# Reordering the one-hot transposes, their PSUM copies, the list copy and the message wait in the attention edge loop, on TensorE and ScalarE

A Trainium2 kernel in raw Bass, reviewed for correctness before it was run.

## The reference

~~~python
import numpy as np
import jax
import jax.numpy as jnp
def _softmax(x, axis=-1):
    return jax.nn.softmax(x, axis=axis)
def _gelu(x):
    return jax.nn.gelu(x, approximate=True)
def _silu(x):
    return jax.nn.silu(x)
def _sigmoid(x):
    return jax.nn.sigmoid(x)
def _layernorm(x, axis=-1, eps=1e-05):
    m = jnp.mean(x, axis=axis, keepdims=True)
    v = jnp.var(x, axis=axis, keepdims=True)
    return (x - m) / jnp.sqrt(v + eps)
def _scatter_add(tgt, idx, src, axis=0):
    return tgt.at[idx].add(src)
def _segment_sum(src, seg, n):
    return jax.ops.segment_sum(src, seg, n)
kernel_name = 'mk_gnn_resnorm_d2_gnn_r8_02f851'
def setup_inputs(seed: int=0):
    np.random.seed(seed)
    _w = jnp.asarray
    def _rec_inputs():
        import jax
        import jax.numpy as jnp
        _gk = jax.random.key(seed)
        x = -8.776e-05 + 1 * jax.random.normal(jax.random.fold_in(_gk, 1), (6250, 128), jnp.float32)
        _s = jax.random.randint(jax.random.fold_in(_gk, 2), (100000,), 0, 6250, jnp.int32)
        _d = jax.random.randint(jax.random.fold_in(_gk, 3), (100000,), 0, 6250, jnp.int32)
        _loop = jnp.arange(6250, dtype=jnp.int32)
        src = jnp.concatenate([_s, _d, _loop])
        dst = jnp.concatenate([_d, _s, _loop])
        _o = jnp.argsort(dst, stable=True)
        src = src[_o]
        dst = dst[_o]
        edge_type_4 = jax.random.randint(jax.random.fold_in(_gk, 12), (206250,), 0, 4, jnp.int32)
        node_type_3 = jax.random.randint(jax.random.fold_in(_gk, 13), (6250,), 0, 3, jnp.int32)
        return (x, src, dst, edge_type_4, node_type_3)
    x, src, dst, edge_type_4, node_type_3 = _rec_inputs()
    def _L0_gnn_setup():
        import jax, jax.numpy as jnp
        import numpy as np
        import math
        N, E, D, T, R, H = (5000, 80000, 128, 3, 4, 8)
        DK = D // H
        def _hgt_forward(node_inp, node_type, edge_index, edge_type, Wk, bk, Wq, bq, Wv, bv, Wa, ba, rel_pri, rel_att, rel_msg, skip, ln_g, ln_b):
            n = node_inp.shape[0]
            out_dim = Wk.shape[2]
            n_heads, d_k = (rel_att.shape[1], rel_att.shape[2])
            sqrt_dk = math.sqrt(d_k)
            rng = jnp.arange(n)
            def type_proj(W, b):
                all_t = jnp.einsum('ni,tio->tno', node_inp, W) + b[:, None, :]
                return all_t[node_type, rng]
            k = type_proj(Wk, bk)
            q = type_proj(Wq, bq)
            v = type_proj(Wv, bv)
            src, dst = (edge_index[0], edge_index[1])
            q_e = q[dst].reshape(-1, n_heads, d_k)
            k_e = k[src].reshape(-1, n_heads, d_k)
            v_e = v[src].reshape(-1, n_heads, d_k)
            k_rot = jnp.zeros_like(k_e)
            msg = jnp.zeros_like(v_e)
            n_rel = rel_att.shape[0]
            for r in range(n_rel):
                m = (edge_type == r)[:, None, None]
                k_rot = k_rot + jnp.where(m, jnp.einsum('ehd,hdf->ehf', k_e, rel_att[r]), 0.0)
                msg = msg + jnp.where(m, jnp.einsum('ehd,hdf->ehf', v_e, rel_msg[r]), 0.0)
            att = (q_e * k_rot).sum(-1) * rel_pri[edge_type] / sqrt_dk
            seg_max = jax.ops.segment_max(att, dst, num_segments=n)
            seg_max = jnp.where(jnp.isfinite(seg_max), seg_max, 0.0)
            ex = jnp.exp(att - seg_max[dst])
            denom = jax.ops.segment_sum(ex, dst, num_segments=n)[dst] + 1e-16
            alpha = ex / denom
            out_e = (msg * alpha[:, :, None]).reshape(-1, out_dim)
            aggr = jax.ops.segment_sum(out_e, dst, num_segments=n)
            h = jax.nn.gelu(aggr, approximate=False)
            trans_all = jnp.einsum('no,top->tnp', h, Wa) + ba[:, None, :]
            trans = trans_all[node_type, rng]
            a = jax.nn.sigmoid(skip)[node_type][:, None]
            res = trans * a + node_inp * (1.0 - a)
            mu = res.mean(-1, keepdims=True)
            var = ((res - mu) ** 2).mean(-1, keepdims=True)
            normed = (res - mu) * jax.lax.rsqrt(var + 1e-05)
            return normed * ln_g[node_type] + ln_b[node_type]
        key = jax.random.key(seed)
        ks = jax.random.split(key, 16)
        glorot = lambda k, shape, fan: jax.random.normal(k, shape, jnp.float32) * math.sqrt(2.0 / fan)
        inp = {'node_inp': jax.random.normal(ks[0], (N, D), jnp.float32), 'node_type': jax.random.randint(ks[1], (N,), 0, T), 'edge_index': jax.random.randint(ks[2], (2, E), 0, N), 'edge_type': jax.random.randint(ks[3], (E,), 0, R), 'Wk': glorot(ks[4], (T, D, D), 2 * D), 'bk': jnp.zeros((T, D), jnp.float32), 'Wq': glorot(ks[5], (T, D, D), 2 * D), 'bq': jnp.zeros((T, D), jnp.float32), 'Wv': glorot(ks[6], (T, D, D), 2 * D), 'bv': jnp.zeros((T, D), jnp.float32), 'Wa': glorot(ks[7], (T, D, D), 2 * D), 'ba': jnp.zeros((T, D), jnp.float32), 'rel_pri': jnp.ones((R, H), jnp.float32), 'rel_att': glorot(ks[8], (R, H, DK, DK), 2 * DK), 'rel_msg': glorot(ks[9], (R, H, DK, DK), 2 * DK), 'skip': jnp.ones((T,), jnp.float32), 'ln_g': jnp.ones((T, D), jnp.float32), 'ln_b': jnp.zeros((T, D), jnp.float32)}
        return inp
    _L0_gnn_all = _L0_gnn_setup()
    _L0_gnn_in = {k: v for k, v in _L0_gnn_all.items() if k in ('Wk', 'bk', 'Wq', 'bq', 'Wv', 'bv', 'Wa', 'ba', 'rel_pri', 'rel_att', 'rel_msg', 'skip', 'ln_g', 'ln_b')}
    del _L0_gnn_all
    def _L1_gnn_setup():
        import jax, jax.numpy as jnp
        import numpy as np
        BN_EPS = 1e-05
        def _batchnorm(h, gamma, beta):
            mean = jnp.mean(h, axis=0)
            var = jnp.mean(jnp.square(h - mean), axis=0)
            return (h - mean) * jax.lax.rsqrt(var + BN_EPS) * gamma + beta
        key = jax.random.key(seed)
        ks = jax.random.split(key, 8)
        N, E, D, H = (12500, 200000, 128, 128)
        x = jax.random.normal(ks[0], (N, D), dtype=jnp.float32)
        edge_index = jax.random.randint(ks[1], (2, E), 0, N, dtype=jnp.int64)
        s = 1.0 / np.sqrt(D)
        return {'x': x, 'edge_index': edge_index, 'eps': jnp.zeros((), dtype=jnp.float32), 'W1': jax.random.uniform(ks[2], (D, H), jnp.float32, -s, s), 'b1': jax.random.uniform(ks[3], (H,), jnp.float32, -s, s), 'g1': jnp.ones((H,), jnp.float32), 'be1': jnp.zeros((H,), jnp.float32), 'W2': jax.random.uniform(ks[4], (H, H), jnp.float32, -s, s), 'b2': jax.random.uniform(ks[5], (H,), jnp.float32, -s, s), 'g2': jnp.ones((H,), jnp.float32), 'be2': jnp.zeros((H,), jnp.float32)}
    _L1_gnn_all = _L1_gnn_setup()
    _L1_gnn_in = {k: v for k, v in _L1_gnn_all.items() if k in ('eps', 'W1', 'b1', 'g1', 'be1', 'W2', 'b2', 'g2', 'be2')}
    del _L1_gnn_all
    return {'x': x, 'src': src, 'dst': dst, 'edge_type_4': edge_type_4, 'node_type_3': node_type_3, 'L0_gnn_Wk': _L0_gnn_in['Wk'], 'L0_gnn_bk': _L0_gnn_in['bk'], 'L0_gnn_Wq': _L0_gnn_in['Wq'], 'L0_gnn_bq': _L0_gnn_in['bq'], 'L0_gnn_Wv': _L0_gnn_in['Wv'], 'L0_gnn_bv': _L0_gnn_in['bv'], 'L0_gnn_Wa': _L0_gnn_in['Wa'], 'L0_gnn_ba': _L0_gnn_in['ba'], 'L0_gnn_rel_pri': _L0_gnn_in['rel_pri'], 'L0_gnn_rel_att': _L0_gnn_in['rel_att'], 'L0_gnn_rel_msg': _L0_gnn_in['rel_msg'], 'L0_gnn_skip': _L0_gnn_in['skip'], 'L0_gnn_ln_g': _L0_gnn_in['ln_g'], 'L0_gnn_ln_b': _L0_gnn_in['ln_b'], 'L1_gnn_eps': _L1_gnn_in['eps'], 'L1_gnn_W1': _L1_gnn_in['W1'], 'L1_gnn_b1': _L1_gnn_in['b1'], 'L1_gnn_g1': _L1_gnn_in['g1'], 'L1_gnn_be1': _L1_gnn_in['be1'], 'L1_gnn_W2': _L1_gnn_in['W2'], 'L1_gnn_b2': _L1_gnn_in['b2'], 'L1_gnn_g2': _L1_gnn_in['g2'], 'L1_gnn_be2': _L1_gnn_in['be2']}
def reference(x, src, dst, edge_type_4, node_type_3, L0_gnn_Wk, L0_gnn_bk, L0_gnn_Wq, L0_gnn_bq, L0_gnn_Wv, L0_gnn_bv, L0_gnn_Wa, L0_gnn_ba, L0_gnn_rel_pri, L0_gnn_rel_att, L0_gnn_rel_msg, L0_gnn_skip, L0_gnn_ln_g, L0_gnn_ln_b, L1_gnn_eps, L1_gnn_W1, L1_gnn_b1, L1_gnn_g1, L1_gnn_be1, L1_gnn_W2, L1_gnn_b2, L1_gnn_g2, L1_gnn_be2):
    import jax
    import jax.numpy as jnp
    def _L0_gnn_ref(node_inp, node_type, edge_index, edge_type, Wk, bk, Wq, bq, Wv, bv, Wa, ba, rel_pri, rel_att, rel_msg, skip, ln_g, ln_b):
        import jax, jax.numpy as jnp
        import numpy as np
        import math
        N, E, D, T, R, H = (5000, 80000, 128, 3, 4, 8)
        DK = D // H
        def _hgt_forward(node_inp, node_type, edge_index, edge_type, Wk, bk, Wq, bq, Wv, bv, Wa, ba, rel_pri, rel_att, rel_msg, skip, ln_g, ln_b):
            n = node_inp.shape[0]
            out_dim = Wk.shape[2]
            n_heads, d_k = (rel_att.shape[1], rel_att.shape[2])
            sqrt_dk = math.sqrt(d_k)
            rng = jnp.arange(n)
            def type_proj(W, b):
                all_t = jnp.einsum('ni,tio->tno', node_inp, W) + b[:, None, :]
                return all_t[node_type, rng]
            k = type_proj(Wk, bk)
            q = type_proj(Wq, bq)
            v = type_proj(Wv, bv)
            src, dst = (edge_index[0], edge_index[1])
            q_e = q[dst].reshape(-1, n_heads, d_k)
            k_e = k[src].reshape(-1, n_heads, d_k)
            v_e = v[src].reshape(-1, n_heads, d_k)
            k_rot = jnp.zeros_like(k_e)
            msg = jnp.zeros_like(v_e)
            n_rel = rel_att.shape[0]
            for r in range(n_rel):
                m = (edge_type == r)[:, None, None]
                k_rot = k_rot + jnp.where(m, jnp.einsum('ehd,hdf->ehf', k_e, rel_att[r]), 0.0)
                msg = msg + jnp.where(m, jnp.einsum('ehd,hdf->ehf', v_e, rel_msg[r]), 0.0)
            att = (q_e * k_rot).sum(-1) * rel_pri[edge_type] / sqrt_dk
            seg_max = jax.ops.segment_max(att, dst, num_segments=n)
            seg_max = jnp.where(jnp.isfinite(seg_max), seg_max, 0.0)
            ex = jnp.exp(att - seg_max[dst])
            denom = jax.ops.segment_sum(ex, dst, num_segments=n)[dst] + 1e-16
            alpha = ex / denom
            out_e = (msg * alpha[:, :, None]).reshape(-1, out_dim)
            aggr = jax.ops.segment_sum(out_e, dst, num_segments=n)
            h = jax.nn.gelu(aggr, approximate=False)
            trans_all = jnp.einsum('no,top->tnp', h, Wa) + ba[:, None, :]
            trans = trans_all[node_type, rng]
            a = jax.nn.sigmoid(skip)[node_type][:, None]
            res = trans * a + node_inp * (1.0 - a)
            mu = res.mean(-1, keepdims=True)
            var = ((res - mu) ** 2).mean(-1, keepdims=True)
            normed = (res - mu) * jax.lax.rsqrt(var + 1e-05)
            return normed * ln_g[node_type] + ln_b[node_type]
        return _hgt_forward(node_inp, node_type, edge_index, edge_type, Wk, bk, Wq, bq, Wv, bv, Wa, ba, rel_pri, rel_att, rel_msg, skip, ln_g, ln_b)
    def _L1_gnn_ref(x, edge_index, eps, W1, b1, g1, be1, W2, b2, g2, be2):
        import jax, jax.numpy as jnp
        import numpy as np
        BN_EPS = 1e-05
        def _batchnorm(h, gamma, beta):
            mean = jnp.mean(h, axis=0)
            var = jnp.mean(jnp.square(h - mean), axis=0)
            return (h - mean) * jax.lax.rsqrt(var + BN_EPS) * gamma + beta
        N = x.shape[0]
        src, dst = (edge_index[0], edge_index[1])
        agg = jax.ops.segment_sum(x[src], dst, num_segments=N)
        h = (1.0 + eps) * x + agg
        h = jax.nn.relu(_batchnorm(h @ W1 + b1, g1, be1))
        h = jax.nn.relu(_batchnorm(h @ W2 + b2, g2, be2))
        return h + x
    edge_index = jnp.stack([src, dst])
    x = _layernorm(x + _L0_gnn_ref(x, node_type_3, edge_index, edge_type_4, L0_gnn_Wk, L0_gnn_bk, L0_gnn_Wq, L0_gnn_bq, L0_gnn_Wv, L0_gnn_bv, L0_gnn_Wa, L0_gnn_ba, L0_gnn_rel_pri, L0_gnn_rel_att, L0_gnn_rel_msg, L0_gnn_skip, L0_gnn_ln_g, L0_gnn_ln_b), axis=-1)
    x = _layernorm(x + _L1_gnn_ref(x, edge_index, L1_gnn_eps, L1_gnn_W1, L1_gnn_b1, L1_gnn_g1, L1_gnn_be1, L1_gnn_W2, L1_gnn_b2, L1_gnn_g2, L1_gnn_be2), axis=-1)
    return x
_drawn_inputs = setup_inputs
def setup_inputs(seed=0):
    import zlib
    import numpy as np
    out = dict(_drawn_inputs(seed))
    spreads = {'L0_gnn_bk': (0.0, 0.354),
     'L0_gnn_bq': (0.0, 0.327),
     'L0_gnn_bv': (0.0, 0.1),
     'L0_gnn_ba': (0.0, 0.1),
     'L0_gnn_rel_pri': (1.0, 0.2),
     'L0_gnn_skip': (1.0, 0.2),
     'L0_gnn_ln_g': (1.0, 0.2),
     'L0_gnn_ln_b': (0.0, 0.1),
     'L1_gnn_g1': (1.0, 0.2),
     'L1_gnn_be1': (0.0, 0.278),
     'L1_gnn_g2': (1.0, 0.2),
     'L1_gnn_be2': (0.0, 0.1)}
    factors = {'L1_gnn_b1': 8.0, 'L1_gnn_b2': 8.0}
    for name, (base, spread) in spreads.items():
        noise = np.random.default_rng([zlib.crc32(name.encode()), seed]).standard_normal(out[name].shape)
        drawn = base * np.exp(spread * noise) if base else spread * noise
        out[name] = jnp.asarray(drawn.astype(out[name].dtype))
    for name, factor in factors.items():
        out[name] = (out[name] * factor).astype(out[name].dtype)
    return out
~~~

## The kernel before

This version passed the check below.

Parts that the change does not touch are left out, as marked.

~~~python
from contextlib import ExitStack
import concourse.bass as bass
from concourse import mybir
F32 = mybir.dt.float32
BF16 = mybir.dt.bfloat16
I32 = mybir.dt.int32
ALU = mybir.AluOpType
ACT = mybir.ActivationFunctionType
AX = mybir.AxisListType
P = 128
HEADS = 8
DK = 16
RELS = 4
TYPES = 3
STEPS = 16
SLOTS = 4
BIG = 1.0e30
LN_EPS = 1e-5
BN_EPS = 1e-5
C_KVROW, C_KEY, C_FIRST, C_LAST, C_HEAD, C_HEADKEY, C_SRC = range(7)
REC = 7 * STEPS
M_EXP, M_MAX, M_KEY = P, P + HEADS, P + 2 * HEADS
SUMW = P + HEADS
ROWW = P + 2 * HEADS + 1
# ... lines 25 to 37 left out
def gnn_kernel(nc, x, src, dst, edge_type, node_type, Wk, bk, Wq, bq, Wv, bv, Wa, ba, rel_pri, rel_att,
               rel_msg, skip, ln_g, ln_b, eps, W1, b1, g1, be1, W2, b2, g2, be2, out):
    N = x.shape[0]
    E = src.shape[0]
    NB = -(-N // P)
    LASTN = N - (NB - 1) * P
    NT = -(-E // P)
    TAIL = NT * P - E
    SG = -(-(NT + NB - 1) // P)
    S = SG * P
    ROUNDS = S // STEPS
    ENTRIES = 2 * S
    LG = ENTRIES // P
    MERGES = 5
    MR = -(-(LG + NB - 1) // MERGES)
    PADNODE = NB * P - 1
    EC = 7
    assert NB % EC == 0 and NB % 2 == 1 and PADNODE >= N and TAIL > 0 and ROUNDS % SLOTS == 0
    NPAD = NB * P
    NCONST = 49
    FULLE = [d for d in range(64, 4000) if E % d == 0][0]
# ... lines 59 to 69 left out
    with ExitStack() as ctx:
        def sb(name, shape, dt=F32):
            return ctx.enter_context(nc.sbuf_tensor(name, shape, dt))[:, :]
        sems = {}
        def sem(name):
            if name not in sems:
                sems[name] = ctx.enter_context(nc.semaphore(name))
            return sems[name]
        bank = [ctx.enter_context(nc.psum_tensor(f"bank{i}", [P, 512], F32))[:, :] for i in range(8)]
        A2 = LG * ROWW
        A3 = A2 + NB * (SUMW + 1)
        AR = max(10 * S, SLOTS * STEPS * 2 * P, A3 + ENTRIES, A3 + EC * (SUMW + P))
        QW = max(NB * 3 * P, 2 * NPAD + 6 * EC * P, 4 * ENTRIES)
        arena = sb("arena", [P, AR])
        X = sb("X", [P, NB * P])
# ... lines 85 to 103 left out
        ident = sb("ident", [P, P])
        identb = sb("identb", [P, P], BF16)
        ones1 = sb("ones1", [1, P])
        Wa_s = sb("Wa_s", [P, TYPES * P])
# ... lines 108 to 149 left out
        NK = NB - 1
# ... lines 151 to 161 left out
        RING = 4
# ... lines 163 to 169 left out
        def rec_col(u, c):
            return rec_slot[u][:, c * STEPS:(c + 1) * STEPS]
        def hot_step(par, t):
            o = (par * STEPS + t) * P
            return hot[:, o:o + P]
        def hot_step_bf16(par, t):
            o = (par * STEPS + t) * P * 2
            return hotb[:, o + 1:o + 2 * P:2]
        AW = SUMW + 1
# ... lines 179 to 189 left out
        MS = MR * MERGES
# ... lines 191 to 200 left out
        EW = EC * P
# ... lines 202 to 212 left out
        CH = [(c, min(c + 512, NPAD)) for c in range(0, NPAD, 512)]
# ... lines 214 to 349 left out
            sp.sem_inc(sem("x1_ready"), 1)
            def load_round2(k, u):
                load_blks(k, u, "blk2_loaded")
                sp.dma_start(rec_slot[u], rec_d[bass.ds(k, 1)].rearrange("o e c -> (o e) c")).then_inc(sem(f"rec2_loaded{u}"), 16)
            for u in range(SLOTS):
                load_round2(u, u)
            with sp.Fori(0, ROUNDS // SLOTS - 1) as i:
                for u in range(SLOTS):
                    k = SLOTS * i + u
                    sp.wait_ge(sem("agg_done"), STEPS * (k + 2))
                    load_round2(k + SLOTS, u)
            sp.wait_ge(sem("agg_done"), STEPS * (ROUNDS - SLOTS + 2))
            sp.dma_start(rec_slot[0], rec_d[ROUNDS]).then_inc(sem("rec2_loaded0"), 16)
            def store_out(lo, n, cnt):
                sp.dma_start(out[lo * P:(lo + n) * P, :].rearrange("(b p) f -> p b f", p=P),
                             X.rearrange("p (b f) -> p b f", f=P)[:, lo:lo + n, :]).then_inc(sem("out_stored"), 16)
            for c in range(NB // EC):
                sp.wait_ge(sem("out_made"), c + 1)
                store_out(c * EC, EC if c < NB // EC - 1 else EC - 1, c)
            sp.dma_start(out[NK * P:N, :], X[0:LASTN, NK * P:NB * P]).then_inc(sem("out_stored"), 16)
            sp.wait_ge(sem("out_stored"), 16 * (NB // EC + 1))
        @block.gpsimd
        def _(pool):
            made = sem("patterns_made")
            pool.iota(iota_i, [[1, P]], base=0, channel_multiplier=0).then_inc(made, 1)
            pool.iota(misc_i[:, 0:SG], [[P, SG]], base=0, channel_multiplier=1).then_inc(made, 1)
            pool.iota(misc_i[:, SG:SG + 1], [[0, 1]], base=0, channel_multiplier=1).then_inc(made, 1)
            pool.iota(tcount_i, [[1, NT]], base=1, channel_multiplier=0).then_inc(made, 1)
            pool.wait_ge(sem("order_checked"), 1)
            unsorted = pool.value_load(unsorted_i[:, :])
            with pool.If(unsorted > 0):
                pool.sem_inc(sem("tile_free"), 1)
                with pool.Fori(0, NT) as t:
                    pool.wait_ge(sem("tile_ranked"), t + 2)
                    pool.sem_inc(sem("pool_places"), 1)
                    pool.indirect_dma_start(sorted_d, bass.IndirectOffsetOnAxis(ap=place_i, axis=0), edge3,
                                            None).then_inc(sem("tile_placed"), 16)
                    pool.wait_ge(sem("tile_placed"), 16 * (t + 1))
                    pool.sem_inc(sem("tile_free"), 1)
            def gather(to, table, idx):
                return pool.indirect_dma_start(to, None, table, bass.IndirectOffsetOnAxis(ap=idx, axis=0))
            pool.wait_ge(sem("tiles_made"), 1)
            for g in range(SG):
                for w, table in ((2, dst_p), (3, src_p), (4, typ_p)):
                    gather(W(w)[:, g * P:(g + 1) * P].bitcast(I32), table,
                           tile_i[:, g:g + 1]).then_inc(sem("rows_gathered"), 16)
            pool.wait_ge(sem("tab_free"), NB + 2)
            def gather_kv(u):
                for t in range(STEPS):
                    gather(kv_slot[u][:, t * 2 * P:(t + 1) * 2 * P], kvtab,
                           rec_col(u, C_KVROW).bitcast(I32)[:, t:t + 1]).then_inc(sem(f"kv_loaded{u}"), 16)
            for u in range(SLOTS):
                pool.wait_ge(sem(f"rec_loaded{u}"), 16)
                gather_kv(u)
            with pool.Fori(1, ROUNDS // SLOTS) as i:
                for u in range(SLOTS):
                    pool.wait_ge(sem("msg_ready"), 4 * (SLOTS * (i - 1) + u + 1) + 1)
                    pool.wait_ge(sem(f"rec_loaded{u}"), 16 * (i + 1))
                    pool.sem_inc(sem("pool_rounds"), 1)
                    gather_kv(u)
            pool.wait_ge(sem("msg_ready"), 4 * ROUNDS + 1)
            pool.iota(mtile_i, [[1, MS]], base=0, channel_multiplier=0).then_inc(made, 1)
            pool.iota(mlast_i, [[1, LG - 1]], base=1, channel_multiplier=0).then_inc(made, 1)
            pool.wait_ge(sem("x1_ready"), 1)
            def gather_x(u):
                for t in range(STEPS):
                    gather(xg_slot[u][:, t * P:(t + 1) * P], x1_d,
                           rec_col(u, C_SRC).bitcast(I32)[:, t:t + 1]).then_inc(sem(f"xg_loaded{u}"), 16)
            for u in range(SLOTS):
                pool.wait_ge(sem(f"rec2_loaded{u}"), 16)
                gather_x(u)
            with pool.Fori(1, ROUNDS // SLOTS) as i:
                for u in range(SLOTS):
                    pool.wait_ge(sem(f"rec2_loaded{u}"), 16 * (i + 1))
                    pool.sem_inc(sem("pool_rounds"), 1)
                    gather_x(u)
        @block.scalar
        def _(act):
            link = Chain(act, sem("act_chain"))
            def copy(to, of, **kw):
                return act.activation(to, of, ACT.Copy, **kw)
            for c in range(-(-NT // 512)):
                n = min(NT - c * 512, 512)
                act.wait_ge(sem("starts_spread"), c + 1)
                copy(starts[:, c * 512:c * 512 + n], bank[c][:, 0:n]).then_inc(sem("starts_copied"), 1)
            act.wait_ge(sem("consts_loaded"), 16 * NCONST)
            act.activation(skip_s, skip_s, ACT.Sigmoid).then_inc(sem("skip_gated"), 1)
            def copy_xmT(b, u):
                act.wait_ge(sem("xm_turned"), b + 1)
                copy(xmT[u], bank[u][:, 0:384]).then_inc(sem("xmT_copied"), 1)
            def copy_kvT(b, u):
                act.wait_ge(sem("qkv_made"), b + 1)
                copy(kvT[u], bank[2 + u][:, 0:256]).then_inc(sem("kvT_copied"), 1)
            def copy_tabk(b, u):
                act.wait_ge(sem("tab_made"), b + 1)
                act.wait_ge(sem("tab_free"), b + 1)
                copy(tab_s[u].rearrange("p (r c) -> p r c", r=RELS)[:, :, 0:P],
                     bank[4 + u].rearrange("p (r c) -> p r c", r=RELS)).then_inc(sem("tabk_copied"), 1)
            copy_xmT(0, 0)
            with act.Fori(0, NK // 2) as i:
                for u in range(2):
                    b = 2 * i + u
                    copy_kvT(b, u)
                    copy_xmT(b + 1, 1 - u)
                    copy_tabk(b, u)
            copy_kvT(NK, 0)
            copy_tabk(NK, 0)
            for g in range(SG):
                act.wait_ge(sem("reca_turned"), g + 1)
                act.wait_ge(sem("recs_free"), g + 1)
                copy(rec_s[g % 2].rearrange("e (k c s) -> e c k s", c=7, s=STEPS)[:, C_KEY:C_HEAD + 1],
                     bank[g % 2 * 2].rearrange("e (c k s) -> e c k s", c=4, s=STEPS)).then_inc(sem("reca_copied"), 1)
            def copy_hotT(k):
                for q in range(4):
                    act.wait_ge(sem("hot_turned"), 4 * k + q + 1)
                    copy(hotT[:, q * 512:(q + 1) * 512],
                         bank[3 + q % 2].bitcast(BF16)[:, 0:512]).then_inc(sem("hotT_copied"), 1)
            def copy_list(k, u):
                act.wait_ge(sem("ends_summed"), k + 1)
                copy(listed[0:2 * STEPS, u * ROWW:(u + 1) * ROWW],
                     bank[7][0:2 * STEPS, u % 2 * 256:u % 2 * 256 + ROWW]).then_inc(sem("list_copied"), 1)
            copy_hotT(0)
            with act.Fori(0, ROUNDS // SLOTS) as i:
                for u in range(SLOTS):
                    k = SLOTS * i + u
                    act.wait_ge(sem("shift_turned"), k + 1)
                    act.activation(weight, bank[2][:, P:2 * P], ACT.Exp).then_inc(sem("exp_done"), 1)
                    copy_list(k, u)
                    copy_hotT(k + 1)
            copy_list(ROUNDS, 0)
            for w, to in ((0, mT), (1, keyT)):
                for c in range(-(-LG // 4)):
                    n = min(LG - 4 * c, 4) * P
                    act.wait_ge(sem("list_turned"), w * (-(-LG // 4)) + c + 1)
                    copy(to[:, c * 512:c * 512 + n], bank[c][0:HEADS, 0:n]).then_inc(sem("list_taken"), 1)
            act.wait_ge(sem("mshift_made"), 1)
            act.activation(mT, mT, ACT.Exp).then_inc(sem("mexp_done"), 1)
            with act.Fori(0, NB // EC) as i:
                act.wait_ge(sem("aggr_made"), i + 1)
                act.activation(hbuf, res, ACT.Gelu).then_inc(sem("gelu_done"), 1)
                for j in range(EC):
                    act.wait_ge(sem("hm_turned"), EC * i + j + 1)
                    copy(hmT[:, j * 384:(j + 1) * 384], bank[j][:, 0:384]).then_inc(sem("hmT_copied"), 1)
                for n in range(2):
                    act.wait_ge(sem("var_made"), 2 * i + n + 1)
                    act.activation(stat[:, 0:EC], stat[:, EC:2 * EC], ACT.Sqrt).then_inc(sem("root_made"), 1)
            for c, (lo, hi) in enumerate(CH):
                act.wait_ge(sem("x1_turned"), c + 1)
                copy(aggT[:, lo:hi], bank[c % 8][:, 0:hi - lo], scale=cols[:, 7:8]).then_inc(sem("agg_begun"), 1)
            for m, y in ((0, y1), (1, y2)):
                for c, (lo, hi) in enumerate(CH):
                    act.wait_ge(sem("lin_made"), m * len(CH) + c + 1)
                    act.activation(y[:, lo:hi], bank[c % 8][:, 0:hi - lo], ACT.Identity,
                                   bias=cols[:, 3 * m:3 * m + 1]).then_inc(sem("lin_copied"), 1)
                act.wait_ge(sem("bvar_made"), m + 1)
                act.activation(stat[:, 0:1], stat[:, 1:2], ACT.Sqrt).then_inc(sem("broot_made"), 1)
                act.wait_ge(sem("bscale_made"), m + 1)
                for lo, hi in CH:
                    act.activation(y[:, lo:hi], y[:, lo:hi], ACT.Relu, bias=stat[:, 3:4],
                                   scale=stat[:, 2:3]).then_inc(sem("relu_done"), 1)
            for c in range(NB // EC):
                act.wait_ge(sem("ovar_made"), c + 1)
                act.activation(stat[:, 0:EC], stat[:, EC:2 * EC], ACT.Sqrt).then_inc(sem("oroot_made"), 1)
        @block.tensor
        def _(pe):
            mm, turn = nc.tensor.matmul, nc.tensor.transpose
            PE_ = mybir.EngineType.PE
            pe.wait_ge(sem("descents_counted"), 1)
            mm(bank[0][0:1, 0:1], before_f[:, 0:1], ones_f[:, 0:1], start=True, stop=True).then_inc(sem("descents_summed"), 1)
            pe.wait_ge(sem("order_checked"), 1)
            unsorted = pe.value_load(unsorted_i[:, :])
            with pe.If(unsorted > 0):
                with pe.Fori(0, NT) as t:
                    pe.wait_ge(sem("digits_hot"), t + 1)
                    mm(bank[0][:, 0:NB], one_lo, one_hi, start=True, stop=True).then_inc(sem("count_made"), 1)
                pe.wait_ge(sem("counts_made"), 1)
                mm(bank[0][:, 0:NB], earlier, counts, start=True, stop=True)
                mm(bank[0][:, 128:128 + NB], ones_f, counts, start=True, stop=True).then_inc(sem("prefix_made"), 1)
                with pe.Fori(0, NT) as t:
                    pe.wait_ge(sem("digits2_hot"), t + 1)
                    turn(bank[1][:, 0:P], one_lo, ident).then_inc(sem("lo_turned"), 1)
                    pe.wait_ge(sem("loT_copied"), t + 1)
                    mm(bank[0][:, 0:NB], one_loT, nextp, start=True, stop=True)
                    mm(bank[0][:, 128:128 + NB], one_lo, one_hi, start=True, stop=True).then_inc(sem("base_made"), 1)
            pe.wait_ge(sem("start_made"), 1)
            for c in range(-(-NT // 512)):
                n = min(NT - c * 512, 512)
                mm(bank[c][:, 0:n], ones1, start_row[:, c * 512:c * 512 + n],
                   start=True, stop=True).then_inc(sem("starts_spread"), 1)
            def turn_xm(b, u):
                pe.wait_ge(sem("xm_made"), b + 1)
                for t in range(TYPES):
                    last = turn(bank[u][:, t * P:(t + 1) * P], xm[u][:, t * P:(t + 1) * P], ident)
                last.then_inc(sem("xm_turned"), 1)
            def make_qkv(b, u):
                pe.wait_ge(sem("xmT_copied"), b + 1)
                hot3 = types_s[:, u * P:(u + 1) * P]
                for j, w in enumerate((Wk_s, Wv_s)):
                    o = bank[2 + u][:, j * P:(j + 1) * P]
                    for t in range(TYPES):
                        mm(o, w[:, t * P:(t + 1) * P], xmT[u][:, t * P:(t + 1) * P], start=(t == 0), stop=False)
                    mm(o, bias3[:, j * P:(j + 1) * P], hot3, start=False, stop=True)
                o = bank[2 + u][:, 2 * P:3 * P]
                for t in range(TYPES):
                    mm(o, xmT[u][:, t * P:(t + 1) * P], Wq_s[:, t * P:(t + 1) * P], start=(t == 0), stop=False)
                mm(o, hot3, bias3[:, 2 * P:3 * P], start=False, stop=True).then_inc(sem("qkv_made"), 1)
            def make_tab(b, u):
                pe.wait_ge(sem("kvT_copied"), b + 1)
                mm(bank[4 + u], kvT[u][:, 0:P], relk, start=True, stop=True)
                mm(bank[6 + u], kvT[u][:, P:2 * P], relv, start=True, stop=True).then_inc(sem("tab_made"), 1)
            pe.wait_ge(sem("consts_loaded"), 16 * NCONST)
            pe.wait_ge(sem("masks_made"), 1)
            pe.wait_ge(sem("starts_copied"), -(-NT // 512))
            turn_xm(0, 0)
            with pe.Fori(0, NK // 2) as i:
                for u in range(2):
                    b = 2 * i + u
                    pe.wait_ge(sem("bank_free"), b + 1)
                    make_qkv(b, u)
                    turn_xm(b + 1, 1 - u)
                    make_tab(b, u)
            pe.wait_ge(sem("bank_free"), NK + 1)
            make_qkv(NK, 0)
            make_tab(NK, 0)
            pe.wait_ge(sem("arrays_made"), 1)
            pe.wait_ge(sem("tabk_copied"), NB)
            turn(bank[4][0:SG, 0:P], small[:, SG:2 * SG], ident).then_inc(sem("blk_turned"), 1)
            for g in range(SG):
                if g >= 2:
                    pe.wait_ge(sem("reca_copied"), g - 1)
                    pe.wait_ge(sem("recb_copied"), g - 1)
                for j, w in enumerate((7, 1, 2, 9)):
                    last = turn(bank[g % 2 * 2][:, j * P:(j + 1) * P], W(w)[:, g * P:(g + 1) * P], ident)
                last.then_inc(sem("reca_turned"), 1)
                for j, w in enumerate((3, 8, 6)):
                    last = turn(bank[g % 2 * 2 + 1][:, j * P:(j + 1) * P], W(w)[:, g * P:(g + 1) * P], ident)
                last.then_inc(sem("recb_turned"), 1)
            def turn_hot(k, par):
                for q in range(4):
                    pe.wait_ge(sem("hot_made"), 4 * k + q + 1)
                    if q >= 2:
                        pe.wait_ge(sem("hotT_copied"), 4 * k + q - 1)
                    for t in range(4):
                        last = turn(bank[3 + q % 2].bitcast(BF16)[:, t * P:(t + 1) * P],
                                    hot_step_bf16(par, 4 * q + t), identb)
                    last.then_inc(sem("hot_turned"), 1)
            def spread_q(k, q, regs):
                pe.wait_ge(sem("hotT_copied"), 4 * k + q + 1)
                for t in range(4):
                    for part in range(3):
                        last = mm(bank[q % 2][:, t * P:(t + 1) * P], hotT[:, (4 * q + t) * P:(4 * q + t + 1) * P],
                                  Qsplit[:, bass.ds(regs[4 * q + t] * (3 * P) + part * P, P)],
                                  start=(part == 0), stop=(part == 2))
                last.then_inc(sem("q_spread"), 1)
            pe.wait_ge(sem("blk_loaded0"), 16)
            pe.wait_ge(sem("reca_copied"), SG)
            pe.wait_ge(sem("recb_copied"), SG)
            regs = load_regs(PE_, blk_slot[0][:, 0:STEPS], NB - 1)
            turn_hot(0, 0)
            for q in range(2):
                spread_q(0, q, regs)
            def sum_edges(k, u, ts):
                for t in ts:
                    if t % 2 == 0:
                        pe.wait_ge(sem("acc_done"), STEPS * k + t + 2)
                    mm(bank[5 + t % RING // 2][:, t % 2 * 256:t % 2 * 256 + SUMW], hot_step((u + 1) % 2, t),
                       rows3[:, t, 0:SUMW], start=True, stop=True).then_inc(sem("sum_made"), 1)
                    last = mm(bank[7][0:2 * STEPS, u % 2 * 256:u % 2 * 256 + ROWW],
                              ends[:, t * 2 * STEPS:(t + 1) * 2 * STEPS], rows3[:, t, :],
                              start=(t == 0), stop=(t == STEPS - 1))
                    if t == STEPS - 1:
                        last.then_inc(sem("ends_summed"), 1)
            with pe.Fori(0, ROUNDS // SLOTS) as i:
                for u in range(SLOTS):
                    k = SLOTS * i + u
                    regs = [None] * 8 + list(load_regs(PE_, blk_slot[u][:, 8:16], NB - 1))
                    pe.wait_ge(sem("msg_ready"), 4 * k + 1)
                    for q in (2, 3):
                        pe.wait_ge(sem("q_used"), 4 * k + q - 1)
                        spread_q(k, q, regs)
                        sum_edges(k, u, range(2 * q - 4, 2 * q - 2))
                    sum_edges(k, u, range(4, 6))
                    pe.wait_ge(sem("att_made"), 4 * (k + 1))
                    turn(bank[2][:, 0:P], att, ident).then_inc(sem("att_turned"), 1)
                    sum_edges(k, u, range(6, 12))
                    pe.wait_ge(sem("shift_made"), k + 1)
                    turn(bank[2][:, P:2 * P], shifted, ident)
                    turn(bank[2][:, 2 * P:3 * P], seg, ident).then_inc(sem("shift_turned"), 1)
                    sum_edges(k, u, range(12, 16))
                    pe.wait_ge(sem(f"blk_loaded{(u + 1) % SLOTS}"), 16 * (i + 1 + (u + 1) // SLOTS))
                    turn_hot(k + 1, (u + 1) % 2)
                    regs = load_regs(PE_, blk_slot[(u + 1) % SLOTS][:, 0:8], NB - 1)
                    for q in range(2):
                        pe.wait_ge(sem("q_used"), 4 * k + q + 3)
                        spread_q(k + 1, q, regs)
            pe.wait_ge(sem("msg_ready"), 4 * ROUNDS + 1)
            sum_edges(ROUNDS, 0, range(STEPS))
            pe.wait_ge(sem("mval_made"), 1)
            pe.wait_ge(sem("list_copied"), ROUNDS + 1)
            nc4 = -(-LG // 4)
            for w, of in ((0, mval), (1, key8)):
                for c in range(nc4):
                    if w:
                        pe.wait_ge(sem("list_taken"), c + 1)
                    for g in range(4 * c, min(4 * c + 4, LG)):
                        last = turn(bank[c][0:HEADS, g % 4 * P:(g % 4 + 1) * P], of[:, g * HEADS:(g + 1) * HEADS], ident)
                    last.then_inc(sem("list_turned"), 1)
            pe.wait_ge(sem("keys_filled"), 1)
            pe.wait_ge(sem("list_taken"), 2 * nc4)
            for g in range(LG):
                last = turn(bank[1][:, g * HEADS:(g + 1) * HEADS], keyT[:, g * P:(g + 1) * P], ident[0:HEADS, 0:HEADS])
            last.then_inc(sem("keys_back"), 1)
            pe.wait_ge(sem("mexp_done"), 1)
            for g in range(LG):
                last = turn(bank[0][:, g * HEADS:(g + 1) * HEADS], mT[:, g * P:(g + 1) * P], ident[0:HEADS, 0:HEADS])
            last.then_inc(sem("factors_back"), 1)
            pe.wait_ge(sem("mblk_made"), 1)
            mm(bank[4][:, 0:MS], ones1, mblk_f, start=True, stop=True).then_inc(sem("mbase_spread"), 1)
            with pe.Fori(0, MR) as i:
                regs = load_regs(PE_, mtile_i[:, bass.ds(i * MERGES, MERGES)], LG - 1)
                for j in range(MERGES):
                    pe.wait_ge(sem("mhot_made"), MERGES * i + j + 1)
                    mm(bank[2 + j // 3][:, j % 3 * AW:(j % 3 + 1) * AW], hot[:, j * P:(j + 1) * P],
                       plist[:, bass.ds(regs[j] * ROWW, AW)], start=True, stop=True).then_inc(sem("msum_made"), 1)
            with pe.Fori(0, NB // EC) as i:
                pe.wait_ge(sem("hm_made"), i + 1)
                for j in range(EC):
                    for t in range(TYPES):
                        last = turn(bank[j][:, t * P:(t + 1) * P], hm[:, (t * EC + j) * P:(t * EC + j + 1) * P], ident)
                    last.then_inc(sem("hm_turned"), 1)
                for j in range(EC):
                    pe.wait_ge(sem("hmT_copied"), EC * (i + 1))
                    hot3 = types_s[:, j * P:(j + 1) * P]
                    o = bank[j // 4][:, j % 4 * P:(j % 4 + 1) * P]
                    for t in range(TYPES):
                        mm(o, hmT[:, (j * TYPES + t) * P:(j * TYPES + t + 1) * P], Wa_s[:, t * P:(t + 1) * P],
                           start=(t == 0), stop=False)
                    mm(o, hot3, bias3[:, 3 * P:4 * P], start=False, stop=True)
                    last = mm(bank[2 + j // 2][:, j % 2 * 256:j % 2 * 256 + 256], hot3, bias3[:, 4 * P:6 * P],
                              start=True, stop=True)
                last.then_inc(sem("trans_made"), 1)
            pe.wait_ge(sem("x1_made"), NB // EC)
            for c, (lo, hi) in enumerate(CH):
                if c >= 8:
                    pe.wait_ge(sem("agg_begun"), c - 7)
                for b in range(lo // P, hi // P):
                    last = turn(bank[c % 8][:, b * P - lo:b * P - lo + P], X[:, b * P:(b + 1) * P], ident)
                last.then_inc(sem("x1_turned"), 1)
            pe.wait_ge(sem("agg_begun"), len(CH))
            with pe.Fori(0, ROUNDS // SLOTS) as i:
                for u in range(SLOTS):
                    k = SLOTS * i + u
                    pe.wait_ge(sem(f"xg_loaded{u}"), 16 * STEPS * (i + 1))
                    for t in range(STEPS):
                        if t % 4 == 0:
                            pe.wait_ge(sem("hot2_made"), 4 * k + t // 4 + 1)
                            pe.wait_ge(sem("agg_done"), STEPS * k + t + 4)
                        mm(bank[t // 4][:, t % 4 * P:(t % 4 + 1) * P], xg_slot[u][:, t * P:(t + 1) * P],
                           hot_step(u % 2, t), start=True, stop=True).then_inc(sem("agg_made"), 1)
            pe.wait_ge(sem("agg_done"), STEPS * (ROUNDS + 1))
            for m, of in ((0, aggT), (1, y1)):
                if m:
                    pe.wait_ge(sem("relu_done"), len(CH))
                for c, (lo, hi) in enumerate(CH):
                    if m * len(CH) + c >= 8:
                        pe.wait_ge(sem("lin_copied"), m * len(CH) + c - 7)
                    mm(bank[c % 8][:, 0:hi - lo], W12[:, m * P:(m + 1) * P], of[:, lo:hi],
                       start=True, stop=True).then_inc(sem("lin_made"), 1)
            pe.wait_ge(sem("relu_done"), 2 * len(CH))
            for c in range(NB // EC):
                if c >= 4:
                    pe.wait_ge(sem("h2_used"), c - 3)
                for j in range(EC):
                    last = turn(bank[c % 4 * 2 + j // 4][:, j % 4 * P:(j % 4 + 1) * P],
                                y2[:, (c * EC + j) * P:(c * EC + j + 1) * P], ident)
                last.then_inc(sem("h2_turned"), 1)
        @block.vector
        def _(dve):
            v = nc.vector
            link = Chain(dve, sem("dve_chain"))
            then = link.then
            DVE_ = mybir.EngineType.DVE
            v.memset(tail_d, PADNODE).then_inc(sem("tails_set"), 1)
            v.memset(tail_z, 0).then_inc(sem("tails_set"), 1)
            v.memset(relk, 0.0)
            v.memset(relv, 0.0).then_inc(sem("rels_zeroed"), 1)
            v.memset(X[:, NK * P:NB * P], 0.0)
            v.memset(ntype_i, 0)
            v.memset(types_i, 0).then_inc(sem("nodes_zeroed"), 1)
            v.memset(resets, 0.0).then_inc(sem("resets_zeroed"), 1)
            v.memset(ones1, 1.0)
            dve.wait_ge(sem("patterns_made"), 4)
            v.tensor_copy(iota_f, iota_i)
            v.tensor_copy(step_f, misc_i[:, 0:SG])
            v.tensor_copy(tcol, misc_i[0:TYPES, SG:SG + 1])
            v.tensor_copy(tcount, tcount_i)
            then(v.tensor_copy(pcol, misc_i[:, SG:SG + 1]))
            v.tensor_scalar(identb, iota_f, pcol, None, ALU.is_equal)
            then(v.tensor_scalar(ident, iota_f, pcol, None, ALU.is_equal))
            v.memset(ones_f, 1.0)
            dve.wait_ge(sem("order_loaded"), 48)
            then(v.tensor_tensor(descents[:, 0:NT - 1], order_a[:, 0:NT - 1], order_b[:, 0:NT - 1], ALU.is_gt))
            then(v.memset(descents[:, NT - 1:NT], 0.0))
# ... lines 753 to 837 left out
            def mask_x(b, u):
                v.tensor_scalar(types_s[:, u * P:(u + 1) * P], onehot3[:, bass.ds(b * P, P)], 0.0, None, ALU.add)
                for t in range(TYPES):
                    last = v.tensor_scalar(xm[u][:, t * P:(t + 1) * P], X[:, bass.ds(b * P, P)],
                                           tmask[:, bass.ds(t * NB + b, 1)], None, ALU.mult)
                last.then_inc(sem("xm_made"), 1)
            def split_q(b, u):
                dve.wait_ge(sem("kvT_copied"), b + 1)
# ... lines 846 to 893 left out
            for g in range(SG):
# ... lines 895 to 900 left out
                v.tensor_copy(to[:, C_SRC].bitcast(I32), of[:, 2]).then_inc(sem("recb_copied"), 1)
            def one_hot_quad(par, u, q, made):
                key = rec_col(u, C_KEY)[:, 4 * q:4 * q + 4]
                v.tensor_tensor(hot[:, (par * STEPS + 4 * q) * P:(par * STEPS + 4 * q + 4) * P]
                                .rearrange("e (t n) -> e t n", n=P),
                                iota_f.unsqueeze(1).to_broadcast([P, 4, P]), spread(key, P),
                                ALU.is_equal).then_inc(made, 1)
            def one_hot(par, u, made):
                for q in range(4):
                    one_hot_quad(par, u, q, made)
            v.memset(acc, 0.0).then_inc(sem("acc_done"), RING)
            dve.wait_ge(sem("rec_loaded0"), 16)
            dve.wait_ge(sem("rec_stored0"), 16 * ((SG + 1) // 2))
            dve.wait_ge(sem("rec_stored1"), 16 * (SG // 2))
            dve.wait_ge(sem("acc_done"), RING)
            one_hot(0, 0, sem("hot_made"))
            v.memset(ends, 0.0)
            v.memset(hot[:, STEPS * P:2 * STEPS * P], 0.0)
            v.memset(rows, 0.0).then_inc(sem("msg_ready"), 1)
            def add_sums(k, ts, regs):
                for t in ts:
# ... lines 922 to 928 left out
            with dve.Fori(0, ROUNDS // SLOTS) as i:
                for u in range(SLOTS):
# ... lines 931 to 974 left out
                    for q in range(4):
                        dve.wait_ge(sem("sum_made"), STEPS * k + 4 * q + 4)
                        one_hot_quad((u + 1) % 2, (u + 1) % SLOTS, q, sem("hot_made"))
                        add_sums(k, ((10,), (11,), (12,), ())[q], regs)
                    dve.wait_ge(sem("ends_summed"), k + 1)
# ... lines 980 to 990 left out
                    for q in range(4):
                        tt = slice(4 * q, 4 * q + 4)
                        v.tensor_tensor(rows3[:, tt, 0:P].rearrange("e t (h d) -> e t h d", d=DK),
                                        kv3[:, tt, P:2 * P].rearrange("e t (h d) -> e t h d", d=DK),
                                        w3[:, tt].unsqueeze(3).to_broadcast([P, 4, HEADS, DK]),
                                        ALU.mult).then_inc(sem("msg_ready"), 1)
                        add_sums(k, ((), (14,), (15,), ())[q], regs)
            add_sums(ROUNDS, range(STEPS), load_regs(DVE_, blk_slot[SLOTS - 1], NB - 1))
# ... lines 999 to 1133 left out
            for m, y in ((0, y1), (1, y2)):
                for c, (lo, hi) in enumerate(CH):
                    dve.wait_ge(sem("lin_copied"), m * len(CH) + c + 1)
                    last = v.bn_stats(stat[:, 8 + 6 * c:14 + 6 * c], y[:, lo:min(hi, N)])
                then(last)
                then(v.bn_aggr(stat[:, 4:6], stat[:, 8:8 + 6 * len(CH)]))
                v.tensor_scalar(stat[:, 1:2], stat[:, 5:6], BN_EPS, None, ALU.add).then_inc(sem("bvar_made"), 1)
# ... lines 1141 to 1160 left out
_INS = ["x", "src", "dst", "edge_type_4", "node_type_3"] + ["L0_gnn_" + n for n in (
    "Wk", "bk", "Wq", "bq", "Wv", "bv", "Wa", "ba", "rel_pri", "rel_att", "rel_msg", "skip", "ln_g", "ln_b")] + [
    "L1_gnn_" + n for n in ("eps", "W1", "b1", "g1", "be1", "W2", "b2", "g2", "be2")]
def kernel(**inputs):
# ... lines 1165 to 1169 left out
    for name in _INS:
# ... lines 1171 to 1174 left out
        args.append(nc.dram_tensor(f"in_{name}", a.shape, mybir.dt.from_np(a.dtype), kind="ExternalInput").ap())
    out = nc.dram_tensor("out_x", tuple(inputs["x"].shape), F32, kind="ExternalOutput").ap()
# ... lines 1177 to 1180 left out
~~~

## The change

The change shortens the critical path of each attention round. TensorE transposes the first quad of the next round's one-hots between edge sums 13 and 14 instead of after all sixteen. ScalarE copies the first two transposed quads before it evacuates the list bank, so the next round's query spread can start sooner. TensorE also spreads quad 2 of the queries before it waits for the previous round's messages, because only the edge sums read those messages.

~~~diff
--- before.py
+++ after.py
@@ -458,25 +458,26 @@
                 act.wait_ge(sem("reca_turned"), g + 1)
                 act.wait_ge(sem("recs_free"), g + 1)
                 copy(rec_s[g % 2].rearrange("e (k c s) -> e c k s", c=7, s=STEPS)[:, C_KEY:C_HEAD + 1],
                      bank[g % 2 * 2].rearrange("e (c k s) -> e c k s", c=4, s=STEPS)).then_inc(sem("reca_copied"), 1)
-            def copy_hotT(k):
-                for q in range(4):
+            def copy_hotT(k, qs):
+                for q in qs:
                     act.wait_ge(sem("hot_turned"), 4 * k + q + 1)
                     copy(hotT[:, q * 512:(q + 1) * 512],
                          bank[3 + q % 2].bitcast(BF16)[:, 0:512]).then_inc(sem("hotT_copied"), 1)
             def copy_list(k, u):
                 act.wait_ge(sem("ends_summed"), k + 1)
                 copy(listed[0:2 * STEPS, u * ROWW:(u + 1) * ROWW],
                      bank[7][0:2 * STEPS, u % 2 * 256:u % 2 * 256 + ROWW]).then_inc(sem("list_copied"), 1)
-            copy_hotT(0)
+            copy_hotT(0, range(4))
             with act.Fori(0, ROUNDS // SLOTS) as i:
                 for u in range(SLOTS):
                     k = SLOTS * i + u
                     act.wait_ge(sem("shift_turned"), k + 1)
                     act.activation(weight, bank[2][:, P:2 * P], ACT.Exp).then_inc(sem("exp_done"), 1)
+                    copy_hotT(k + 1, (0, 1))
                     copy_list(k, u)
-                    copy_hotT(k + 1)
+                    copy_hotT(k + 1, (2, 3))
             copy_list(ROUNDS, 0)
             for w, to in ((0, mT), (1, keyT)):
                 for c in range(-(-LG // 4)):
                     n = min(LG - 4 * c, 4) * P
@@ -583,17 +584,16 @@
                 last.then_inc(sem("reca_turned"), 1)
                 for j, w in enumerate((3, 8, 6)):
                     last = turn(bank[g % 2 * 2 + 1][:, j * P:(j + 1) * P], W(w)[:, g * P:(g + 1) * P], ident)
                 last.then_inc(sem("recb_turned"), 1)
-            def turn_hot(k, par):
-                for q in range(4):
-                    pe.wait_ge(sem("hot_made"), 4 * k + q + 1)
-                    if q >= 2:
-                        pe.wait_ge(sem("hotT_copied"), 4 * k + q - 1)
-                    for t in range(4):
-                        last = turn(bank[3 + q % 2].bitcast(BF16)[:, t * P:(t + 1) * P],
-                                    hot_step_bf16(par, 4 * q + t), identb)
-                    last.then_inc(sem("hot_turned"), 1)
+            def turn_hot_quad(k, par, q):
+                pe.wait_ge(sem("hot_made"), 4 * k + q + 1)
+                if q >= 2:
+                    pe.wait_ge(sem("hotT_copied"), 4 * k + q - 1)
+                for t in range(4):
+                    last = turn(bank[3 + q % 2].bitcast(BF16)[:, t * P:(t + 1) * P],
+                                hot_step_bf16(par, 4 * q + t), identb)
+                last.then_inc(sem("hot_turned"), 1)
             def spread_q(k, q, regs):
                 pe.wait_ge(sem("hotT_copied"), 4 * k + q + 1)
                 for t in range(4):
                     for part in range(3):
@@ -604,9 +604,10 @@
             pe.wait_ge(sem("blk_loaded0"), 16)
             pe.wait_ge(sem("reca_copied"), SG)
             pe.wait_ge(sem("recb_copied"), SG)
             regs = load_regs(PE_, blk_slot[0][:, 0:STEPS], NB - 1)
-            turn_hot(0, 0)
+            for q in range(4):
+                turn_hot_quad(0, 0, q)
             for q in range(2):
                 spread_q(0, q, regs)
             def sum_edges(k, u, ts):
                 for t in ts:
@@ -622,23 +623,26 @@
             with pe.Fori(0, ROUNDS // SLOTS) as i:
                 for u in range(SLOTS):
                     k = SLOTS * i + u
                     regs = [None] * 8 + list(load_regs(PE_, blk_slot[u][:, 8:16], NB - 1))
-                    pe.wait_ge(sem("msg_ready"), 4 * k + 1)
                     for q in (2, 3):
                         pe.wait_ge(sem("q_used"), 4 * k + q - 1)
                         spread_q(k, q, regs)
+                        pe.wait_ge(sem("msg_ready"), 4 * k + 1)
                         sum_edges(k, u, range(2 * q - 4, 2 * q - 2))
                     sum_edges(k, u, range(4, 6))
                     pe.wait_ge(sem("att_made"), 4 * (k + 1))
                     turn(bank[2][:, 0:P], att, ident).then_inc(sem("att_turned"), 1)
                     sum_edges(k, u, range(6, 12))
                     pe.wait_ge(sem("shift_made"), k + 1)
                     turn(bank[2][:, P:2 * P], shifted, ident)
                     turn(bank[2][:, 2 * P:3 * P], seg, ident).then_inc(sem("shift_turned"), 1)
-                    sum_edges(k, u, range(12, 16))
+                    sum_edges(k, u, range(12, 14))
+                    turn_hot_quad(k + 1, (u + 1) % 2, 0)
+                    sum_edges(k, u, range(14, 16))
                     pe.wait_ge(sem(f"blk_loaded{(u + 1) % SLOTS}"), 16 * (i + 1 + (u + 1) // SLOTS))
-                    turn_hot(k + 1, (u + 1) % 2)
+                    for q in range(1, 4):
+                        turn_hot_quad(k + 1, (u + 1) % 2, q)
                     regs = load_regs(PE_, blk_slot[(u + 1) % SLOTS][:, 0:8], NB - 1)
                     for q in range(2):
                         pe.wait_ge(sem("q_used"), 4 * k + q + 3)
                         spread_q(k + 1, q, regs)
~~~

## The check

The check is the build for the chip, then a run in the instruction-level simulator with its race detector on. The run must end, and the outputs must be finite and agree with the reference within bounds. The ways it can end:

A. it passes
B. a data race: two accesses to the same memory (SBUF, PSUM or DRAM) that nothing orders, a PSUM bank conflict among them
C. a semaphore race: a wait that different increments can meet, or an increment or clear that is not ordered with a wait and can change what the wait sees
D. deadlock or hang: instructions wait on each other for ever, whether the build finds the cycle, the simulator stops, or the run times out
E. NaN or inf turns up in an output or on the way
F. wrong values: finite, but they differ from the reference by more than the check allows
G. a read of memory that was never written or still holds another tile's data, or an access out of bounds
H. the build refuses the kernel: no space, an operand or instruction that the hardware rules do not allow, or a check of the builder such as low-precision accumulation
I. the chip stops the program with an error

## The review, before the run

**Message wait moved.** `spread_q(k, 2, regs)` now precedes `pe.wait_ge(sem("msg_ready"), 4 * k + 1)`. It reads `hotT` and `Qsplit` and writes `bank[0]`. It is guarded by `q_used >= 4k+1` and `hotT_copied >= 4k+3`. `rows3` and `ends` are read only in `sum_edges`, which still follows the wait. Safe.

**`hot`.** VectorE rewrites quad 0 of parity `(u+1)%2` after `sum_made >= 16k+4`. The early transpose waits for `hot_made >= 4k+5`. Safe. The `blk_loaded` wait it now precedes protects only `load_regs`.

**Deadlock.** Sum 12 needs `acc_done >= 16k+14`, so adds 0 to 9. The shown schedule `((10,), (11,), (12,), ())` puts one-hot quad 0 before add 10.
- The early transpose therefore needs nothing from sums 14 and 15.
- VectorE's last quad waits for `sum_made >= 16k+16`, and TensorE reaches that without it.
- ScalarE's quad 1 copy needs the quad 1 transpose, which waits for `hot_made` 4k+6 and on TensorE follows sums 14 and 15 and the `blk_loaded` wait, and the list copy then needs `ends_summed`.

No cycle appears in the visible code.

**Banks 3 and 4.** Quads 0 and 1 of round k+1 overwrite what ScalarE read as quads 2 and 3 of round k. `spread_q(k, 3)` has already waited for `hotT_copied >= 4k+4`. Quads 2 and 3 keep their own waits, 4k+5 and 4k+6. Safe.

**`hotT`.** All spreads of round k precede the transpose of quad 0 of round k+1, and ScalarE waits on `hot_turned`. Safe.

**Counts.** Each trip still gives four `hot_turned`, four `hotT_copied` and one `list_copied`. Types, shapes and arithmetic are unchanged.

**Bank 7, inside the loop.** TensorE writes half `u % 2` and ScalarE reads that half in `copy_list`. The next trip writes the other half of the same bank and also uses partitions 0–31. The Trainium skill's PSUM page says engines collide per bank and quadrant, even at disjoint columns, so the two halves do not separate them.

No explicit wait on `list_copied` protects this in the loop; the order comes from ScalarE's program order. In trip k+1, `spread_q(k+1, 2)` waits for `hotT_copied >= 4(k+1)+3`. The quad 2 copy comes after `copy_list(k, u)`, so the loop remains ordered.

**Bank 7, after the loop.** This place deserves the least trust. Let R be `ROUNDS`. The last trip ends with `spread_q(R, 0)` and `spread_q(R, 1)`, whose strongest wait is `hotT_copied >= 4R+2`. The quad 3 transpose also waits only for 4R+2. No `spread_q(R, 2)` exists.

TensorE then waits for `msg_ready >= 4R+1` and runs `sum_edges(ROUNDS, 0, range(STEPS))`, writing columns 0–144 of `bank[7]`. ScalarE's `copy_list(R-1, 3)` reads columns 256–400 there.

Before the change, `copy_list(R-1)` preceded every `copy_hotT(R)`, so 4R+1 already proved the read finished. Now quads 0 and 1 are copied first, and 4R+2 says nothing about the list copy.

The other waits do not close the gap. `msg_ready` and `acc_done` come from VectorE, which needs `exp_done`, and ScalarE issues that before the list copy. `list_copied >= ROUNDS + 1` comes after the sums. The hidden VectorE lines could contain a wait on the list copy, but nothing visible there reads `listed`.

In time, the message stage probably leaves several microseconds, so values would likely be right. A detector that works by ordering would report the unordered pair; one that only looks for overlap might not. The kernel elsewhere orders whole banks: `split_q` waits for `kvT_copied` although ScalarE copies other columns of that bank.

Chances: A 0.28, B 0.63, C 0.02, D 0.03, E 0.01, F 0.01, G 0.01, H 0.005, I 0.005.

Forecast: B.

## The result

The version failed with a data race.

~~~text
PsumBankConflict: PSUM bank conflict (core 0): PE WRITE(bank7) and the earlier Activation READ(bank7) both use PSUM bank 7, partitions 0-31, and nothing orders them: the earlier instruction is Activation instruction #791 and engine PE is only synchronized with Activation instructions through #790. Two engines may not access one 2048-byte PSUM bank within the same 32-partition quadrant at the same time, reads included and whether or not their bytes overlap (here partitions 0-31 on Activation and 0-31 on PE): the bank is one single-ported RAM per partition and the hardware does not arbitrate. On trn2 the NEFF runs to completion and NRT reports TRAINIUM_NC_ERROR_TYPE_PSUM_COLLISION (NRT_EXEC_COMPLETED_WITH_ERR, code 1004), a colliding read can return corrupted data and a colliding Activation or DVE write is mostly dropped; measured for every pairing of a PE write, an Activation read or write and a DVE read or write in one block, clean across quadrants and across banks. Order the two with a semaphore wait, or put them on different banks. (neuron-cc's scheduler fences such pairs, in a pass concourse does not run; Tile serializes the accesses to each PSUM bank.)
Prior Instruction I-1770 : ACT Activation wait:S[ends_summed]>=R[Activation_tmp_1755] out=[dt.float32@listed_set+435:[[580, 32], [1, 145]]] in=[dt.float32@bank7_set+256:[[512, 32], [1, 145]], 0, 1, 0] func=ActivationFunctionType.Copy  update:S[list_copied]++1
Current Instruction I-4399 :  PE Matmult out=[dt.float32@bank7_set:[[512, 32], [1, 145]]] in=[dt.float32@rows_set:[[2320, 128], [1, 145]], dt.float32@ends_set:[[512, 128], [1, 32]]] start_tensor_calc=True stop_tensor_calc=False tile_size=(128, 32) tile_position=(0, 0) 
~~~

## The repair

A later version passed the same check. Against the failing version:

~~~diff
--- before.py
+++ after.py
@@ -641,18 +641,19 @@
                     sum_edges(k, u, range(14, 16))
                     pe.wait_ge(sem(f"blk_loaded{(u + 1) % SLOTS}"), 16 * (i + 1 + (u + 1) // SLOTS))
                     for q in range(1, 4):
                         turn_hot_quad(k + 1, (u + 1) % 2, q)
                     regs = load_regs(PE_, blk_slot[(u + 1) % SLOTS][:, 0:8], NB - 1)
                     for q in range(2):
                         pe.wait_ge(sem("q_used"), 4 * k + q + 3)
                         spread_q(k + 1, q, regs)
             pe.wait_ge(sem("msg_ready"), 4 * ROUNDS + 1)
+            pe.wait_ge(sem("list_copied"), ROUNDS)
             sum_edges(ROUNDS, 0, range(STEPS))
             pe.wait_ge(sem("mval_made"), 1)
             pe.wait_ge(sem("list_copied"), ROUNDS + 1)
             nc4 = -(-LG // 4)
             for w, of in ((0, mval), (1, key8)):
                 for c in range(nc4):
                     if w:
                         pe.wait_ge(sem("list_taken"), c + 1)
                     for g in range(4 * c, min(4 * c + 4, LG)):
~~~

## Why

**The fault.** ScalarE used to run `copy_list(k, u)` before every `copy_hotT(k + 1)`. The failing version runs `copy_hotT(k + 1, (0, 1))`, then `copy_list(k, u)`, then `copy_hotT(k + 1, (2, 3))`. TensorE had no `list_copied` wait before it writes `bank[7]` again. It relied on `hotT_copied`, together with ScalarE's program order, to show that the list had been read.

**Inside the loop the order survives.** The next round's first write to `bank[7]` comes after `spread_q(k, q, regs)` with q = 2, which waits for `hotT_copied >= 4k + 3`. That increment belongs to the quad 2 copy, which follows the list copy of the round before.

**After the loop it does not.**
- E is 206250 and N is 6250, so NT = 1612, NB = 49, SG = 13, S = 1664 and ROUNDS = 104. The last round is k = 103 with u = 3.
- That round ends with the transposes for round 104 and `spread_q` for q = 0 and 1 only. The strongest wait is `hotT_copied >= 4·104 + 2 = 418`.
- `hotT_copied` is 4 before the loop and gains 4 a round. The 418th increment is therefore the quad 1 copy of round 103, now one instruction before the list copy.
- TensorE then waits for `msg_ready >= 417`, which VectorE raises, and starts `sum_edges(ROUNDS, 0, range(STEPS))`.

**The tool's numbers agree.** The scalar block issues 4 copies of starts, 1 sigmoid, 49 · 3 projection copies, 13 record copies and 4 first one-hot copies, 169 in all. Each round then has 6 activations, in the order exp, quad 0, quad 1, list, quad 2, quad 3. In round 103, after 169 + 103 · 6 = 787, quad 1 is #790 and the list copy is #791. The message says exactly that PE is synchronized only through #790.

The operands agree too. `listed_set+435` is 3 · 145, so u = 3, and `bank7_set+256` is the odd half. The matmul starts at `bank7_set` with no offset and at `rows_set` with no offset, so it is t = 0 with an even u. The round after u = 3 is either the next trip's u = 0, which is ordered as above, or the tail. With k = 103 it is the tail.

The columns are disjoint, 256–400 against 0–144. The conflict is over the bank and partitions 0–31, so the alternating halves do not help.

**The repair.** `pe.wait_ge(sem("list_copied"), ROUNDS)` stands before the tail sums. In the lines shown only `copy_list` increments `list_copied`, once per round and in order, so 104 means that `copy_list(103, 3)` has finished. The wait cannot block for ever: that copy needs `ends_summed >= 104`, which TensorE has already issued. It orders the two accesses, so it is a cure and does not merely silence the check.

The repair keeps the new order on ScalarE, the early quad 0 transpose and the moved `msg_ready` wait, and adds no wait inside the loop. None of these needed changing for the check to pass.

**Not settled.** The runs do not show whether the two accesses overlapped in time, nor what values the failing version would have produced. Restoring the list copy to its old place should also remove this conflict; not run.

## On a chip

The Trainium skill's PSUM page says that two engines in one bank and 32-partition quadrant at the same time raise `PSUM_COLLISION`, with status 1004 and mostly wrong data for the reader, even at disjoint columns. Harm therefore needs overlap in time. By the code, TensorE still issues 4 transposes and 24 spread matmuls after its 418 wait, so overlap looks unlikely, but no ordering excludes it and no chip run is shown.

## The review in hindsight

The review was right in both letter and place. The deciding step was to ask, separately for the loop and for the tail, what the highest `hotT_copied` threshold still proves about the list copy. It found 4(k+1)+3 inside the loop and only 4R+2 after it, and noted "No `spread_q(R, 2)` exists." It also refused the alternating column halves as protection, because the rule goes by bank and quadrant.

One thin place is the timing remark that "the message stage probably leaves several microseconds", which was given without a calculation. A firmer basis stood in the code. The quad 3 transpose already waits for 4R+2, so 4 transposes and 24 matmuls follow that wait before the tail sums. ROUNDS could also have been worked out as 104.

## What to carry to other kernels

When instructions on one engine are reordered, find every wait on another engine that uses a later instruction's semaphore as proof that an earlier one finished, and recompute what each threshold proves. Do this again for the code after the loop, where the wait that protects a steady trip may not occur. For PSUM, judge by bank and 32-partition quadrant, since disjoint columns do not separate two engines.
